# A change to a kernel

A Trainium2 kernel in raw Bass. Each change is traced through the code before it is run; then its result is given, and at the end why.

## The inputs

From the reference program:

~~~python
kernel_name = 'mk_gnn_ffn_d4_gnn_r32_e4e3f5'
~~~

The reference program's inputs, by name, type and shape:

~~~text
x: float32 [625, 768]
src: int32 [20000]
dst: int32 [20000]
edge_type_3: int32 [20000]
L0_gnn_W1s: float32 [768, 768]
L0_gnn_b1s: float32 [768]
L0_gnn_W1d: float32 [768, 768]
L0_gnn_b1d: float32 [768]
L0_gnn_attn1: float32 [8, 96]
L0_gnn_ln1_w: float32 [768]
L0_gnn_ln1_b: float32 [768]
L0_gnn_Wos: float32 [768, 768]
L0_gnn_bos: float32 [768]
L0_gnn_Wod: float32 [768, 768]
L0_gnn_bod: float32 [768]
L0_gnn_attno: float32 [1, 768]
L0_gnn_lno_w: float32 [768]
L0_gnn_lno_b: float32 [768]
L0_ffn_ln_w: float32 [768]
L0_ffn_w_router: float32 [768, 16]
L0_ffn_wi: float32 [16, 768, 96]
L0_ffn_wo: float32 [16, 96, 768]
L1_gnn_W1: float32 [1024, 768]
L1_gnn_att_src1: float32 [8, 128]
L1_gnn_att_dst1: float32 [8, 128]
L1_gnn_b1: float32 [1024]
L1_gnn_W2: float32 [768, 1024]
L1_gnn_att_src2: float32 [1, 768]
L1_gnn_att_dst2: float32 [1, 768]
L1_gnn_b2: float32 [768]
L1_ffn_w1: float32 [96, 768]
L1_ffn_b1: float32 [96]
L1_ffn_alpha_w1: float32 [96]
L1_ffn_alpha_a1: float32 [768]
L1_ffn_w2: float32 [768, 96]
L1_ffn_b2: float32 [768]
L1_ffn_alpha_w2: float32 [768]
L1_ffn_alpha_a2: float32 [96]
L2_gnn_W1: float32 [3, 768, 768]
L2_gnn_q1: float32 [768, 4]
L2_gnn_k1: float32 [768, 4]
L2_gnn_b1: float32 [768]
L2_gnn_W2: float32 [3, 768, 768]
L2_gnn_q2: float32 [768, 1]
L2_gnn_k2: float32 [768, 1]
L2_gnn_b2: float32 [768]
L2_ffn_gate_w: float32 [32, 768]
L2_ffn_W1: float32 [32, 768, 64]
L2_ffn_b1: float32 [32, 64]
L2_ffn_W2: float32 [32, 64, 64]
L2_ffn_b2: float32 [32, 64]
L2_ffn_W3: float32 [32, 64, 256]
L2_ffn_b3: float32 [32, 256]
L2_ffn_Wl: float32 [32, 256, 768]
L2_ffn_bl: float32 [32, 768]
L3_gnn_W1: float32 [768, 768]
L3_gnn_b1: float32 [768]
L3_gnn_W2: float32 [768, 768]
L3_gnn_b2: float32 [768]
L3_ffn_router_w: float32 [768, 8]
L3_ffn_w_gate: float32 [8, 768, 768]
L3_ffn_w_up: float32 [8, 768, 768]
L3_ffn_w_down: float32 [8, 768, 768]
L3_ffn_ws_gate: float32 [768, 96]
L3_ffn_ws_up: float32 [768, 96]
L3_ffn_ws_down: float32 [96, 768]
L3_ffn_sg_w: float32 [768, 1]
L3_ffn_sg_b: float32 [1]
~~~

## The kernel

This version passes the check below. Parts that the changes do not touch are left out, as marked.

~~~python
from contextlib import ExitStack, contextmanager
import concourse.bass as bass
from concourse import mybir
ALU = mybir.AluOpType
ACT = mybir.ActivationFunctionType
F32 = mybir.dt.float32
F16 = mybir.dt.float16
BF16 = mybir.dt.bfloat16
I32 = mybir.dt.int32
U32 = mybir.dt.uint32
AX_X = mybir.AxisListType.X
P = 128
NODES = 625
T = (NODES + P - 1) // P
NP = T * P
LAST = NODES - (T - 1) * P
D = 768
KD = D // P
EDGES = 20000
ET = 160
# ... lines 21 to 25 left out
    def __init__(self, sem, credit=CREDIT):
        self.sem, self.base = sem, credit
    def at(self, n):
        return self.base + n
    def close(self, n):
        self.base += n
class Steps:
    def __init__(self, engine, counter):
        self.engine, self.counter, self.first, self.k = engine, counter, counter.base, 0
    def then(self, instruction):
        instruction.then_inc(self.counter.sem, 1)
        self.k += 1
        self.engine.wait_ge(self.counter.sem, self.first + self.k)
    def mark(self, instruction):
        instruction.then_inc(self.counter.sem, 1)
        self.k += 1
        return self.first + self.k
    def await_(self, value):
        self.engine.wait_ge(self.counter.sem, value)
    def done(self):
        self.counter.base = self.first + self.k
    @contextmanager
    def loop(self, start, end, per):
        self.done()
        base = self.counter.base
        with self.engine.Fori(start, end) as i:
            self.first, self.k = base + (i - start) * per, 0
            yield i
            assert self.k == per, (self.k, per)
        self.first, self.k = base + (end - start) * per, 0
COUNTERS = [
# ... lines 57 to 61 left out
    "score_ready", "waited", "copied",
    "grid_a", "grid_b", "grid_used", "sum_ready", "last_sum_ready", "sum_used", "max_ready", "probs_ready", "probs_used",
    "turned", "turned_saved", "mixed", "mixed_saved",
    "elu_ready", "elu_done", "streamed_a", "streamed_b", "stream_used", "gate_rows_a", "gate_rows_b",
    "hidden_ready", "hidden_done", "hidden_used", "second_ready", "second_done",
    "cleared", "hidden_turned", "hidden_saved", "gate_ready", "up_ready", "silu_ready", "down_ready", "made_ready",
    "first_expert", "rows_loaded_b",
    "counts_out", "coef_loaded", "turned_loaded", "merged_ready", "merged_placed", "zeros_out",
]
POOL_DMA_COUNTERS = [f"pair_{j}" for j in range(8)] + ["scattered", "bias_out", "sent", "fetched", "made_out", "made_out_b"]
class Memory:
    pass
def scratch(nc, m, ctx):
    m.stage += 1
    stage = m.stage
    return lambda name, shape, dt: ctx.enter_context(nc.sbuf_tensor(f"{name}_{stage}", shape, dt))
def setup(nc, m, g, one):
    x, src, dst, etype = (g[k] for k in ("x", "src", "dst", "edge_type_3"))
    m.zeros = one("zeros", [P, 800], F32)
    m.clearing = 0
    m.merged = {v.key: one(f"merged_{v.key}", [P, len(v.turned), v.kk, v.columns], F32)
                for stage in ("edges_1", "edges_2") for v in score_vectors(g, stage)}
    m.ident = one("ident", [P, P], F32)
    m.after = one("after", [P, P], F32)
    m.iota16 = one("iota16", [P, NP], F16)
    m.X = one("X", [P, T, D], F32)
    m.H = one("H", [P, T, D], F32)
    m.HT = one("HT", [P, KD, NP], F32)
    m.eps5 = one("eps5", [P, 1], F32)
    m.eps6 = one("eps6", [P, 1], F32)
    m.from_row = one("from_row", [P, ET], U32)
    m.to_row = one("to_row", [P, ET], U32)
    m.cell = one("cell", [P, ET], U32)
    m.counted = one("counted", [P, 3, ET], F32)
    m.minus_to = one("minus_to", [P, ET], F32)
# ... lines 97 to 100 left out
    with ExitStack() as ctx:
        sb = scratch(nc, m, ctx)
# ... lines 103 to 111 left out
        clear, loaded, const = m.c["cleared"], m.c["loaded"], m.c["constants"]
        with nc.Block() as block:
            @block.sync
            def _(sp):
                for name in COUNTERS:
                    sp.sem_inc(m.c[name].sem, CREDIT)
                for k, end in enumerate((src, dst, etype)):
                    sp.dma_start(ends[:, k, :], end).then_inc(loaded.sem, 16)
                sp.dma_start(m.X[:, 0:T - 1, :], x[0:(T - 1) * P].rearrange("(t p) d -> p t d", p=P)).then_inc(loaded.sem, 16)
                sp.wait_ge(clear.sem, clear.at(2))
                sp.dma_start(m.X[0:LAST, T - 1, :], x[(T - 1) * P:NODES]).then_inc(loaded.sem, 16)
            @block.gpsimd
            def _(pool):
                nc.gpsimd.memset(m.X[:, T - 1, :], 0.0).then_inc(clear.sem, 1)
                nc.gpsimd.memset(m.zeros[:], 0.0).then_inc(clear.sem, 1)
# ... lines 127 to 158 left out
class LogCounts:
# ... lines 160 to 165 left out
        self.logs, self.logged, self.ready, self.stored = (m.c[k] for k in ("logs_ready", "logs_done", "log_made", "logs_out"))
    def sync(self, sp):
        rows = lambda a: a.rearrange("(t p) s -> p t s", p=P)
        def store(n):
            sp.wait_ge(self.ready.sem, self.ready.at(n + 1))
            sp.dma_start(rows(self.m.logs[self.relations[n]]), self.count[:, n % 2]).then_inc(self.stored.sem, 16)
# ... lines 172 to 179 left out
    def vector(self, dve, steps, n):
# ... lines 181 to 185 left out
        dve.sem_inc(self.logs.sem, 1)
        dve.wait_ge(self.logged.sem, self.logged.at(n + 1))
        steps.then(vector.tensor_tensor(count, count, mask, ALU.add))
        dve.sem_inc(self.ready.sem, 1)
    def scalar(self, act):
        for n in range(len(self.relations)):
            act.wait_ge(self.logs.sem, self.logs.at(n + 1))
            self.nc.scalar.activation(self.count[:, n % 2], self.count[:, n % 2], ACT.Ln, bias=self.m.zero[:]).then_inc(self.logged.sem, 1)
    def close(self):
        n = len(self.relations)
        self.loads[0].close(16 * ((n + 1) // 2)), self.loads[1].close(16 * (n // 2))
        self.logs.close(n), self.logged.close(n), self.ready.close(n), self.stored.close(16 * n)
def log_counts(nc, m, relation):
    with ExitStack() as ctx:
        logs = LogCounts(nc, m, scratch(nc, m, ctx), [relation])
        with nc.Block() as block:
            @block.sync
            def _(sp):
                logs.sync(sp)
            @block.vector
            def _(dve):
                steps = Steps(dve, m.c["dve_step"])
                logs.vector(dve, steps, 0)
                steps.done()
            @block.scalar
# ... lines 211 to 217 stand in the diff
        mean = sb("mean", [P, T, 2], F32)
        dev = sb("dev", [P, T], F32)
        rdev = sb("rdev", [P, T], F32)
        affine = sb("affine", [P, 2, D], F32) if scale is not None else None
        var_ready, dev_ready, ready, params = (m.c[k] for k in ("variance_ready", "deviation_ready", "rows_ready", "params"))
        with nc.Block() as block:
            @block.sync
            def _(sp):
                if scale is not None:
                    sp.dma_start(affine[:, 0], scale.partition_broadcast(P)).then_inc(params.sem, 16)
# ... lines 228 to 241 stand in the diff
                for t in range(T):
                    for h in range(2):
                        ins = nc.vector.bn_stats(stats[:, t, h], src[:, t, h * 384:(h + 1) * 384])
                steps.then(ins)
                for t in range(T):
                    ins = nc.vector.bn_aggr(mean[:, t], stats[:, t].rearrange("p a b -> p (a b)"))
# ... lines 248 to 250 left out
                if scale is not None:
                    dve.wait_ge(params.sem, params.at(32))
                for t in range(T):
                    ins = nc.vector.tensor_scalar(dst[:, t], src[:, t], mean[:, t, 0:1], rdev[:, t:t + 1],
                                                  ALU.subtract, ALU.mult)
                    if scale is not None:
                        steps.then(ins)
                        steps.then(nc.vector.tensor_tensor(dst[:, t], dst[:, t], affine[:, 0], ALU.mult))
                        ins = nc.vector.tensor_tensor(dst[:, t], dst[:, t], affine[:, 1], ALU.add)
                    if onto is not None:
                        steps.then(ins)
                        ins = nc.vector.tensor_tensor(onto[:, t], onto[:, t], dst[:, t], ALU.add)
# ... lines 263 to 269 left out
            def _(act):
                act.wait_ge(var_ready.sem, var_ready.at(1))
                nc.scalar.activation(dev[:], mean[:, :, 1], ACT.Sqrt, bias=eps[:]).then_inc(dev_ready.sem, 1)
# ... lines 273 to 279 left out
    ready, turned, saved = m.c["rows_ready"], m.c["transposed"], m.c["columns_ready"]
# ... lines 281 to 288 left out
def save_turned(nc, m, act, columns):
    turned, saved = m.c["transposed"], m.c["columns_ready"]
    nk = columns.shape[1]
    for t in range(T):
        act.wait_ge(turned.sem, turned.at(t + 1))
        for k0 in range(0, nk, 4):
            n = min(4, nk - k0)
            src = m.psum[:, 2 * (t % 2) + k0 // 4, 0:n * P].rearrange("p (k c) -> p k c", k=n)
# ... lines 297 to 301 left out
    def __init__(self, key, turned, vectors, r=P, own=False, factor=1.0):
        self.key, self.turned, self.r, self.own, self.factor = key, turned, r, own, factor
# ... lines 304 to 306 left out
        self.columns = self.n * self.chunks if own else self.n
# ... lines 308 to 315 left out
class Merger:
    BANK = 7
# ... lines 318 to 329 left out
    def load(self, sp):
        for v in self.groups:
            at = 0
            for vector in v.vectors:
                with self.nc.allow_non_contiguous_dma("a few thousand numbers"):
                    sp.dma_start(self.coef[v.key][:, :, at:at + vector.shape[1]], vector.rearrange("(j r) n -> r j n", r=v.r)).then_inc(self.coef_in.sem, 16)
# ... lines 336 to 344 left out
    def product(self, pe, n, k):
        v, _ = self.items[n]
        at = sum(u.kk * u.columns for u, _ in self.items[:n]) + k * v.columns
# ... lines 348 to 351 left out
        for c in range(v.chunks):
            first = at + (c * v.n if v.own else 0)
# ... lines 354 to 357 left out
    def empty_bank(self, dve):
        dve.wait_ge(self.ready.sem, self.ready.at(len(self.items)))
        at = 0
        for v, k in self.items:
            src = self.m.psum[:, self.BANK, at:at + v.kk * v.columns].rearrange("p (k n) -> p k n", k=v.kk)
            self.nc.vector.tensor_scalar(self.m.merged[v.key][:, k], src, v.factor, None, ALU.mult)
            at += v.kk * v.columns
    def close(self):
        self.coef_in.close(16 * self.loads), self.turned_in.close(16 * self.chunks_loaded), self.ready.close(len(self.items))
class Job:
    def __init__(self, weights, rows, bias=None, scale=None, merged=None, vector=None, heads=0, scores=None, order="p n -> p n", sizes={}, bias_by=None,
                 to_dram=None):
        self.weights, self.rows, self.bias, self.scale, self.merged = weights, rows, bias, scale, merged
        self.scores, self.order, self.sizes, self.vector, self.heads = scores, order, sizes, vector, heads
        self.bias_by, self.to_dram = bias_by, to_dram
class Projection:
    def __init__(self, nc, m, sb, jobs, loads=()):
        self.nc, self.m, self.jobs, self.loads = nc, m, jobs, loads
        rows, self.width = jobs[0].weights.shape
# ... lines 377 to 379 left out
        self.extra = job.heads if job.merged is None else job.merged.shape[2]
# ... lines 381 to 389 left out
        sp.dma_start(self.weights[:, j % 2, :, 0:self.width], job.weights.rearrange("(k p) f -> p k f", p=P)).then_inc(c.sem, 16)
        if job.bias is not None:
            sp.dma_start(self.bias[:, j % 2], job.bias.partition_broadcast(P)).then_inc(c.sem, 16)
    def start(self, sp):
        for to, source in self.loads:
            sp.dma_start(to, source).then_inc(self.m.c["coef_loaded"].sem, 16)
# ... lines 396 to 402 stand in the diff
        w = width // parts
        ranges = [(c * w, (c + 1) * w) for c in range(parts)]
        if extra == 0:
            score_bank = score_at = None
        elif w + extra <= 512:
# ... lines 408 to 414 left out
        per = 16 if bias is None else 32
        J = len(jobs)
        stores = 0
        with nc.Block() as block:
            @block.sync
            def _(sp):
# ... lines 421 to 426 stand in the diff
                    self.load(sp, j)
                for j, job in enumerate(jobs):
                    if job.to_dram is not None:
                        for t in range(T):
                            sp.wait_ge(saved.sem, saved.at(j * T + t + 1))
                            sp.dma_start(job.to_dram[t * P:(t + 1) * P], job.rows[:, t]).then_inc(stored.sem, 16)
# ... lines 433 to 435 left out
                if logs is not None:
                    logs.sync(sp)
            if logs is not None:
                @block.scalar
                def _(act):
                    logs.scalar(act)
            @block.tensor
            def _(pe):
                for j in range(J):
# ... lines 445 to 456 left out
                    pe.sem_inc(used.sem, 1)
            @block.vector
            def _(dve):
# ... lines 460 to 464 left out
                def merge_rows(j, k):
                    dve.wait_ge(load[j % 2].sem, load[j % 2].at(per * (j // 2 + 1)))
                    dve.wait_ge(coef_in.sem, coef_in.at(16 * len(self.loads)))
                    last = weights[:, j % 2, k, width:width + extra]
# ... lines 469 to 471 left out
                    if k == kk - 1:
                        dve.sem_inc(placed.sem, 1)
# ... lines 474 to 479 left out
                for j, job in enumerate(jobs):
# ... lines 481 to 488 left out
                    for t in range(T):
# ... lines 490 to 497 left out
                        src = m.psum[:, bank:bank + parts, 0:w]
# ... lines 499 to 505 left out
                        if extra:
                            src = m.psum[:, bank + score_bank, score_at:score_at + extra].rearrange(job.order, **job.sizes)
                            if job.bias_by is not None:
                                ins = nc.vector.tensor_tensor(job.scores(t), src, self.bias_score[:].rearrange(job.order, **job.sizes), ALU.add)
                            else:
                                ins = nc.vector.tensor_copy(job.scores(t), src)
                        ins.then_inc(saved.sem, 1)
                        if logs is not None and u < len(logs.relations):
                            logs.vector(dve, steps, u)
# ... lines 515 to 520 left out
        if logs is not None:
            logs.close()
        if extra:
            placed.close(J)
def edge_scores(nc, m, coef, heads, grid, passes, saves, vectors, spare):
    W = D + heads
    U = 8
    from_dram = m.from_dram[heads]
    to_dram = m.to_dram[heads]
    with ExitStack() as ctx:
        sb = scratch(nc, m, ctx)
        low = sb("low", [P, D], F32)
# ... lines 533 to 539 stand in the diff
        part = sb("part", [P, 2, heads], F32)
        C = len(passes)
        HOTS = 4
        distance = sb("distance", [P, 2, NP], F16)
        to_hot = sb("to_hot", [P, HOTS, NP], BF16)
        from_hot = sb("from_hot", [P, HOTS, NP], BF16)
        counts = sb("counts", [P, T, NP], F32)
        counts2 = m.HT[:, 0:T]
        rest = spare[:, :, 0:NP]
        far, counts_out = m.c["distance_step"], m.c["counts_out"]
# ... lines 550 to 560 stand in the diff
            return m.psum[:, T + t // 4, (t % 4) * P:(t % 4 + 1) * P]
# ... lines 562 to 599 stand in the diff
                steps = Steps(dve, m.c["dve_step"])
                def turns(start, end, n_pass):
                    with steps.loop(start, end, (3 if heads > 1 else 2) * U) as i:
                        reduced = None
                        for j in range(U):
                            z, w = summed[:, j % 2], work[:, j % 2]
                            dve.wait_ge(landed[j].sem, landed[j].at(32 * i + 32))
                            dve.wait_ge(scored.sem, scored.at(U * i + j - 1))
                            added = steps.mark(nc.vector.tensor_tensor(z, source_rows[:, j], target_rows[:, j], ALU.add))
                            for c in range(C):
                                q = C * (U * i + j) + c
                                tile = q - n_pass * ET
                                dve.wait_ge(hots_used.sem, hots_used.at(q - HOTS + 1))
                                nc.vector.tensor_scalar(from_hot[:, (C * j + c) % HOTS], m.iota16[:], m.counted[:, passes[n_pass], bass.ds(tile, 1)],
# ... lines 614 to 627 left out
                def finish(j, reduced):
                    steps.await_(reduced)
                    nc.vector.tensor_tensor(score[:, j], part[:, j % 2], summed[:, j % 2, D:W], ALU.add).then_inc(scored.sem, 1)
                steps.then(nc.vector.tensor_scalar(low[:], coef[:], 0.8, None, ALU.mult))
                def save_counts(n_pass, to):
# ... lines 633 to 635 left out
                    nc.vector.tensor_copy(to[:, 4, 512:NP], narrow(4)).then_inc(emptied.sem, 1)
# ... lines 637 to 647 left out
            def _(act):
                def turns(start, end, n_pass):
                    with act.Fori(start, end) as i:
                        for j in range(U * C):
                            q = C * U * i + j
                            tile = q - n_pass * ET
                            act.wait_ge(far.sem, far.at(2 * q - 2))
                            nc.scalar.activation(distance[:, j % 2], m.iota16[:], ACT.Abs, bias=m.minus_to[:, bass.ds(tile, 1)]).then_inc(far.sem, 1)
                            act.wait_ge(hots_used.sem, hots_used.at(q - HOTS + 1))
                            act.wait_ge(far.sem, far.at(2 * q + 1))
                            nc.scalar.activation(to_hot[:, j % HOTS], distance[:, j % 2], ACT.Relu, bias=m.ones[:, 0:1], scale=-1.0).then_inc(to_ready.sem, 1)
                            act.sem_inc(far.sem, 1)
# ... lines 660 to 662 left out
            def _(pe):
# ... lines 664 to 672 left out
                for n_pass in range(C):
# ... lines 674 to 680 left out
                    pieces = merger.pieces[n_pass * len(merger.pieces) // C:(n_pass + 1) * len(merger.pieces) // C]
                    for part, (start, end) in enumerate(zip(cuts, cuts[1:])):
                        with pe.Fori(start, end) as i:
# ... lines 684 to 688 left out
                    for j in range(HOTS):
                        product(q + ET - HOTS + j, j, last=(j == HOTS - 1))
                    pe.wait_ge(hots_used.sem, hots_used.at(q + ET))
                    pe.sem_inc(counted.sem, 1)
            @block.sync
            def _(sp):
                rows = lambda k: m.counts[k].rearrange("(t p) s -> p t s", p=P)
                if C == 2:
                    sp.dma_start(rest, rows(3)).then_inc(params.sem, 16)
                merger.load(sp)
                for k, to in enumerate(saves):
                    sp.wait_ge(emptied.sem, emptied.at(k + 1))
                    sp.dma_start(rows(to), (counts[:], counts2, rest)[k]).then_inc(counts_out.sem, 16)
# ... lines 702 to 708 stand in the diff
            m.c["zeros_out"].close(16 * m.clearing)
        if C == 2:
            params.close(16)
def attend(nc, m, relations, heads, width, values, out, grid=None, broad=None, near=None, logs=()):
    R, Hn = relations, heads
    parts = (width + 511) // 512
# ... lines 715 to 720 left out
    with ExitStack() as ctx:
        sb = scratch(nc, m, ctx)
        log = sb("log_t", [P, 2, R, NP], F32)
        cells = sb("cells", [P, 2, NP, Hn], F32) if grid is not None else None
        total = sb("sum_t", [P, 2, R, NP], F32)
        score = sb("score_t", [P, 2, R, NP], F32)
# ... lines 727 to 730 left out
        turned = sb("turned_t", [P, 2, R, NP], F32)
        with nc.Block() as block:
            @block.sync
            def _(sp):
                for t in range(T):
# ... lines 736 to 739 left out
                    for r in range(R):
                        sp.dma_start(log[:, t % 2, r], m.logs[logs[r]][rows]).then_inc(c.sem, 16)
                    if grid is not None:
                        sp.dma_start(cells[:, t % 2], grid.rearrange("(d s) h -> d s h", s=NP)[rows]).then_inc(c.sem, 16)
# ... lines 744 to 757 left out
            def _(dve):
                steps = Steps(dve, m.c["dve_step"])
                def scores(t, h):
# ... lines 761 to 780 left out
                    if grid is None:
                        dve.sem_inc(s_used.sem, 1)
                    if h == Hn - 1:
                        dve.sem_inc(g_used.sem, 1)
                    if R > 1:
                        steps.then(nc.vector.tensor_reduce(top[:, s, R:R + 1], top[:, s, 0:R], AX_X, ALU.max))
                    last = top[:, s, R:R + 1] if R > 1 else top[:, s, 0:1]
                    nc.vector.tensor_scalar(top[:, s, R + 1:R + 2], last, -1.0, None, ALU.mult).then_inc(x_ready.sem, 1)
                def save(t, h):
# ... lines 790 to 799 left out
                    if parts == 1:
                        src, dst = m.psum[:, 4 + 2 * s, 0:w], out[:, t, h * w:(h + 1) * w]
                    else:
                        src = m.psum[:, 4 + 2 * s:6 + 2 * s, 0:w]
                        dst = out[:, t, 0:width].rearrange("p (c w) -> p c w", c=parts)
                    nc.vector.tensor_scalar(dst, src, share[:, s, 1:2], None, ALU.mult).then_inc(o_saved.sem, 1)
                units = [(t, h) for t in range(T) for h in range(Hn)]
                LAG = 3
# ... lines 808 to 855 left out
            def _(pe):
                def turn(u):
                    pe.wait_ge(p_ready.sem, p_ready.at(u + 1))
                    for r in range(R):
                        v = u * R + r
                        if v >= 2:
                            pe.wait_ge(t_saved.sem, t_saved.at(v - 1))
                        for c in range(T):
                            b = 2 * (v % 2) + c // 4
                            ins = nc.tensor.transpose(m.psum[:, b, (c % 4) * P:(c % 4 + 1) * P], probs[:, u % 2, r, c * P:(c + 1) * P],
                                                      m.ident[:])
                        ins.then_inc(t_ready.sem, 1)
                    pe.wait_ge(t_ready.sem, t_ready.at((u + 1) * R))
                    pe.sem_inc(p_used.sem, 1)
# ... lines 870 to 886 left out
        U = T * Hn
        per = (R + (grid is not None)) * 16
# ... lines 889 to 895 left out
def elu_rows(nc, m, rows, bias=None, plus=None, turned=None, ahead=None):
    e_ready, e_done, params, ready = (m.c[k] for k in ("elu_ready", "elu_done", "params", "rows_ready"))
    with ExitStack() as ctx:
        sb = scratch(nc, m, ctx)
        low = sb("low_part", [P, T, D], F32)
        row = sb("row", [P, D], F32)
        with nc.Block() as block:
            @block.sync
            def _(sp):
                if bias is not None:
                    sp.dma_start(row[:], bias.partition_broadcast(P)).then_inc(params.sem, 16)
# ... lines 907 to 941 left out
        if bias is not None:
            params.close(16)
def gat_v2_block(nc, m, g):
    with ExitStack() as ctx:
        sb = scratch(nc, m, ctx)
# ... lines 947 to 953 stand in the diff
        for layer, (heads, names) in enumerate(((8, ("W1s", "b1s", "W1d", "b1d", "attn1")), (1, ("Wos", "bos", "Wod", "bod", "attno")))):
            attn = g["L0_gnn_" + names[4]]
            with ExitStack() as inner:
                sb1 = scratch(nc, m, inner)
                fs = sb1("fs", [P, T, D + heads], F32)
                coef = sb1("attn_row", [P, D], F32)
                loads = ((coef[:], attn.rearrange("h c -> (h c)").partition_broadcast(P)),)
                with ExitStack() as products:
                    sb2 = scratch(nc, m, products)
                    fd = sb2("fd", [P, T, D + heads], F32)
                    jobs = [Job(g["L0_gnn_" + w], rows, bias=g["L0_gnn_" + b], merged=m.merged["L0_2"][:, k] if layer else None, vector=coef, heads=heads,
                                scores=lambda t, rows=rows: rows[:, t, D:D + heads], bias_by=coef, to_dram=dram)
# ... lines 966 to 972 stand in the diff
                if layer == 0:
                    log_counts(nc, m, 3)
                attend(nc, m, 1, heads, D // heads, [fs], out, grid=grid, logs=(3,))
        elu_rows(nc, m, out)
        normalise(nc, m, out, m.H, m.eps5, g["L0_gnn_lno_w"], g["L0_gnn_lno_b"], onto=m.X)
def first_largest(nc, steps, values, work, top, chosen, rank):
    n = values.shape[2]
    shape = [P, T, n]
    ranks = rank[:, 0:n].unsqueeze(1).to_broadcast(shape)
    steps.then(nc.vector.tensor_reduce(top[:, :, 0], values, AX_X, ALU.max))
    steps.then(nc.vector.tensor_tensor(work, values, top[:, :, 0:1].to_broadcast(shape), ALU.is_lt))
    steps.then(nc.vector.scalar_tensor_tensor(work, work, float(n), ranks, ALU.mult, ALU.add))
    steps.then(nc.vector.tensor_reduce(top[:, :, 1], work, AX_X, ALU.min))
    steps.then(nc.vector.tensor_tensor(chosen, ranks, top[:, :, 1:2].to_broadcast(shape), ALU.is_equal))
def switch_block(nc, m, g):
    E, F, CAP = 16, 96, 64
    normalise(nc, m, m.X, m.H, m.eps5)
    with ExitStack() as ctx:
        sb = scratch(nc, m, ctx)
# ... lines 992 to 1001 left out
        with ExitStack() as inner:
            sb2 = scratch(nc, m, inner)
            row = sb2("ln_w", [P, D], F32)
# ... lines 1005 to 1007 left out
            with nc.Block() as block:
                @block.sync
                def _(sp):
                    sp.dma_start(row[:], g["L0_ffn_ln_w"].partition_broadcast(P)).then_inc(params.sem, 16)
# ... lines 1012 to 1015 left out
                def _(dve):
# ... lines 1017 to 1020 left out
                    dve.sem_inc(v_ready.sem, 1)
# ... lines 1022 to 1024 left out
                    for t in range(T):
                        nc.vector.scalar_tensor_tensor(N[:, t], m.H[:, t], dev[:, t:t + 1], row[:], ALU.mult, ALU.mult).then_inc(ready.sem, 1)
# ... lines 1027 to 1031 left out
                def _(act):
                    act.wait_ge(v_ready.sem, v_ready.at(1))
                    nc.scalar.activation(dev[:], square[:], ACT.Sqrt, bias=m.eps6[:], scale=1.0 / D).then_inc(d_ready.sem, 1)
# ... lines 1035 to 1037 left out
        with ExitStack() as inner:
# ... lines 1039 to 1042 left out
            slot = sb2("slot", [P, T], F32)
            top = sb2("top", [P, T, 2], F32)
            e_ready, e_done, o_ready = m.c["elu_ready"], m.c["elu_done"], m.c["mixed"]
            with nc.Block() as block:
                @block.vector
                def _(dve):
# ... lines 1049 to 1051 left out
                    dve.sem_inc(ready.sem, 1)
                    do(nc.vector.tensor_tensor(power[:], logits[:], top[:, :, 0:1].to_broadcast([P, T, E]), ALU.subtract))
                    dve.sem_inc(e_ready.sem, 1)
# ... lines 1055 to 1088 left out
def switch_experts(nc, m, N, chance, passed, send, fetch, wi, wo, E, F, CAP):
    assert 2 * CAP == P
    Q = E // 2
    load_in, load_out, sent, fetched = (m.c[k] for k in ("streamed_a", "streamed_b", "sent", "fetched"))
# ... lines 1093 to 1096 left out
    with ExitStack() as ctx:
        sb = scratch(nc, m, ctx)
        rows = sb("rows", [P, 2, D], F32)
        columns = sb("columns", [P, 2, KD, P], F32)
# ... lines 1101 to 1105 left out
        with nc.Block() as block:
            @block.gpsimd
            def _(pool):
                for t in range(T):
                    nc.gpsimd.indirect_dma_start(
                        out=m.tokens, out_offset=bass.IndirectOffsetOnAxis(ap=send[:, t:t + 1], axis=0),
                        in_=N[:, t], in_offset=None).then_inc(sent.sem, 16)
                pool.wait_ge(sent.sem, sent.at(16 * T))
                pool.sem_inc(all_sent.sem, 1)
                for q in range(Q):
                    pool.wait_ge(y_saved.sem, y_saved.at(q + 1))
                    pool.sem_inc(m.c["waited"].sem, 1)
                    pool.dma_start(m.made[q * P:(q + 1) * P], made[:, q % 2]).then_inc(y_out[q % 2].sem, 16)
                for slot in y_out:
                    pool.wait_ge(slot.sem, slot.at(16 * Q // 2))
                pool.sem_inc(m.c["waited"].sem, 1)
                for t in range(T):
                    nc.gpsimd.indirect_dma_start(
                        out=got[:, t], out_offset=None, in_=m.made[0:E * CAP],
                        in_offset=bass.IndirectOffsetOnAxis(ap=fetch[:, t:t + 1], axis=0)).then_inc(fetched.sem, 16)
                pool.wait_ge(fetched.sem, fetched.at(16 * T))
                pool.sem_inc(got_ready.sem, 1)
            @block.sync
            def _(sp):
                sp.wait_ge(all_sent.sem, all_sent.at(1))
                for q in range(Q):
                    if q >= 2:
                        sp.wait_ge(x_turned.sem, x_turned.at(q - 1))
                    sp.dma_start(rows[:, q % 2], m.tokens[q * P:(q + 1) * P]).then_inc(x_in[q % 2].sem, 16)
            @block.tensor
            def _(pe):
                def turn(q):
                    pe.wait_ge(x_in[q % 2].sem, x_in[q % 2].at(16 * (q // 2 + 1)))
                    if q:
                        pe.wait_ge(x_saved.sem, x_saved.at(q))
                    for k in range(KD):
                        ins = nc.tensor.transpose(m.psum[:, k // 3, (k % 3) * P:(k % 3 + 1) * P], rows[:, q % 2, k * P:(k + 1) * P], m.ident[:])
                    ins.then_inc(x_turned.sem, 1)
                def first(q):
# ... lines 1145 to 1185 left out
            def _(dve):
                steps = Steps(dve, m.c["dve_step"])
                def save_columns(q):
# ... lines 1189 to 1191 left out
                    nc.vector.tensor_copy(columns[:, q % 2].rearrange("p (c k) n -> p c (k n)", c=2), m.psum[:, 0:2, 0:384]).then_inc(x_saved.sem, 1)
# ... lines 1193 to 1220 left out
        for slot in x_in + y_out:
# ... lines 1222 to 1225 left out
def spread(nc, m, rows, n, broad):
    total = rows.shape[2]
    t_ready, t_saved, o_ready, o_saved, ready = (m.c[k] for k in ("turned", "turned_saved", "mixed", "mixed_saved", "rows_ready"))
    with ExitStack() as ctx:
        sb = scratch(nc, m, ctx)
        pick = sb("pick", [total, n, P], F32)
        turned = sb("turned_s", [total, NP], F32)
        with nc.Block() as block:
            @block.vector
            def _(dve):
                nc.vector.tensor_copy(pick[:], m.ident[0:total, 0:n].unsqueeze(2).to_broadcast([total, n, P])).then_inc(ready.sem, 1)
# ... lines 1237 to 1261 left out
def finish_rows(nc, m, rows, bias, turned=None, relu=False, onto=None, ahead=None):
    width = rows.shape[2]
    params, ready = m.c["params"], m.c["rows_ready"]
    with ExitStack() as ctx:
        sb = scratch(nc, m, ctx)
        row = sb("row", [P, width], F32)
        with nc.Block() as block:
            @block.sync
            def _(sp):
                sp.dma_start(row[:], bias.partition_broadcast(P)).then_inc(params.sem, 16)
# ... lines 1272 to 1295 left out
def gat_block(nc, m, g):
    def scored(layer, sb, values, scores):
# ... lines 1298 to 1300 left out
    with ExitStack() as ctx:
        sb = scratch(nc, m, ctx)
        columns = sb("columns", [P, 8, NP], F32)
        out = sb("out", [P, T, 1024], F32)
        with ExitStack() as inner:
# ... lines 1306 to 1308 left out
            with ExitStack() as product:
                projection = scored(1, scratch(nc, m, product), values, scores)
# ... lines 1311 to 1318 left out
        with ExitStack() as product:
            projection = scored(2, scratch(nc, m, product), values, scores)
# ... lines 1321 to 1330 left out
def quant_block(nc, m, g):
    F = 96
    normalise(nc, m, m.X, m.H, m.eps5)
    with ExitStack() as ctx:
        sb = scratch(nc, m, ctx)
# ... lines 1336 to 1357 left out
        column = lambda a: a.rearrange("(h o) -> h o", o=1)
        with nc.Block() as block:
            @block.sync
            def _(sp):
# ... lines 1362 to 1365 left out
                for to, of in loads:
                    sp.dma_start(to, of).then_inc(params.sem, 16)
# ... lines 1368 to 1370 left out
            def _(dve):
# ... lines 1372 to 1384 left out
                dve.sem_inc(q_ready.sem, 1)
                for t in range(T):
                    quantise(nc, steps, (rest[:, t], rest[:, t]), m.H[:, t], mean[:, 2:3]).then_inc(ready.sem, 1)
                steps.then(nc.vector.tensor_tensor(aw1c[:], aw1c[:], mean[0:F, 0:1], ALU.mult))
                steps.then(nc.vector.tensor_scalar(aw2[:], aw2[:], mean[:, 1:2], None, ALU.mult))
                dve.sem_inc(q_ready.sem, 1)
# ... lines 1391 to 1393 left out
                for t in range(T):
# ... lines 1395 to 1398 left out
                    dve.sem_inc(s_done.sem, 1)
# ... lines 1400 to 1428 left out
            def _(act):
# ... lines 1430 to 1437 left out
                nc.scalar.activation(hid[:].rearrange("p (c n) -> p c n", c=2), m.psum[0:F, 0:2, 0:HALF], ACT.Gelu,
                                     bias=b1c[:], scale=aw1c[:]).then_inc(h_done.sem, 1)
        params.close(16 * 9), ready.close(T), q_ready.close(2), close_turn(m, 1), w_turned.close(1), w_saved.close(1)
        h_ready.close(1), h_done.close(2), s_ready.close(T), s_done.close(T)
def rgat_block(nc, m, g):
    R = 3
    for layer, heads in ((1, 4), (2, 1)):
        W = g[f"L2_gnn_W{layer}"]
        with ExitStack() as ctx:
# ... lines 1447 to 1449 left out
            with ExitStack() as product:
# ... lines 1451 to 1453 left out
                projection = Projection(nc, m, sb2, jobs)
# ... lines 1455 to 1463 left out
def top_two(nc, m, logits, E, eps, gates_dram, ahead):
# ... lines 1465 to 1467 left out
    with ExitStack() as ctx:
        sb = scratch(nc, m, ctx)
        shape = [P, T, E]
        work, first, second, prob = (sb(k, shape, F32) for k in ("work", "first", "second", "prob"))
# ... lines 1472 to 1475 left out
        with nc.Block() as block:
            @block.vector
            def _(dve):
# ... lines 1479 to 1481 left out
                dve.sem_inc(e_ready.sem, 1)
# ... lines 1483 to 1495 left out
                dve.sem_inc(ready.sem, 1)
# ... lines 1497 to 1517 left out
def deep_experts_block(nc, m, g):
    E, HID = 32, 64
    PAIRS = E // 2
    gates_dram = m.gates32
    with ExitStack() as ctx:
        sb = scratch(nc, m, ctx)
# ... lines 1524 to 1534 left out
        def load_large(sp, p, s):
            for to, name in ((w1[:, s].rearrange("p k f -> p (k f)"), "W1"), (w3[:, s].rearrange("p e k f -> p (e k f)"), "W3"),
                             (wl[:, s].rearrange("p e k f -> p (e k f)"), "Wl")):
                sp.dma_start(to, g["L2_ffn_" + name][bass.ds(p, 1)].rearrange("o p f -> (o p) f")).then_inc(load[s].sem, 16)
        def load_small(sp, p, s):
            for h in range(2):
                half = slice(h * HID, (h + 1) * HID)
                sp.dma_start(w2[half, s, half], g["L2_ffn_W2"][bass.ds(p, 1), half].rearrange("o p f -> (o p) f")).then_inc(load[s].sem, 16)
# ... lines 1543 to 1559 left out
        with ExitStack() as inner:
# ... lines 1561 to 1564 left out
            first = sb1("first", [P, 2, NP], F32)
            second = sb1("second", [P, 2, NP], F32)
            row = sb1("row", [HID + 1, 2, D], F32)
            with nc.Block() as block:
                @block.sync
                def _(sp):
# ... lines 1571 to 1575 left out
                    waited = m.c["waited"]
# ... lines 1577 to 1646 left out
                            pool.sem_inc(m.c["waited"].sem, 1)
# ... lines 1648 to 1657 left out
        with nc.Block() as block:
# ... lines 1659 to 1672 left out
            def _(pe):
                for t in range(T):
                    if t >= 2:
                        pe.wait_ge(o_saved.sem, o_saved.at(t - 1))
                    cols = slice(t * P, (t + 1) * P)
# ... lines 1678 to 1686 left out
def gcn_block(nc, m, g):
    with ExitStack() as ctx:
        sb = scratch(nc, m, ctx)
# ... lines 1690 to 1693 left out
        row = sb("row", [P, 2, D], F32)
        params, ready, v_ready, d_ready = (m.c[k] for k in ("params", "rows_ready", "variance_ready", "deviation_ready"))
        projections = [Projection(nc, m, scratch(nc, m, ctx), [Job(g[f"L3_gnn_W{layer}"], values, scale=root)]) for layer in (1, 2)]
        normalise(nc, m, m.X, m.H, m.eps5, turned=m.HT, ahead=projections[0])
# ... lines 1698 to 1727 left out
        for layer in (1, 2):
# ... lines 1729 to 1772 left out
def route_two(nc, m, g, logits, E, mix, share1, share2, alpha, send, fetch, plan, weights):
    NT = tiles_bound(E)
    shape = [P, T, E]
    e_ready, e_done, ready, o_ready = (m.c[k] for k in ("elu_ready", "elu_done", "rows_ready", "mixed"))
    with ExitStack() as ctx:
        sb = scratch(nc, m, ctx)
        work, first, second, prob, chosen, place = (sb(k, shape, F32) for k in ("work", "first", "second", "prob", "chosen", "place"))
# ... lines 1780 to 1871 left out
def gated_experts_block(nc, m, g, out):
    E, HS = 8, 96
    NT = tiles_bound(E)
    with ExitStack() as ctx:
        sb = scratch(nc, m, ctx)
# ... lines 1877 to 1890 left out
        with ExitStack() as inner:
            got = scratch(nc, m, inner)("got", [P, T, 2, D], F32)
            fetched, added, stored = ([m.c[f"pair_{t}"] for t in range(T)], m.c["rows_ready"], m.c["stored"])
            with nc.Block() as block:
                @block.gpsimd
                def _(pool):
                    for t in range(T):
                        for k in range(2):
                            nc.gpsimd.indirect_dma_start(
                                out=got[:, t, k], out_offset=None, in_=m.made,
                                in_offset=bass.IndirectOffsetOnAxis(ap=fetch[:, k, t:t + 1], axis=0)).then_inc(fetched[t].sem, 16)
# ... lines 1902 to 1926 left out
def send_and_share(nc, m, g, send, alpha, HS):
    params, g_ready, s_ready, p_ready, d_ready, d_done = (
        m.c[k] for k in ("params", "hidden_ready", "hidden_done", "hidden_used", "second_ready", "second_done"))
    sent = m.c["sent"]
    with ExitStack() as ctx:
        sb = scratch(nc, m, ctx)
# ... lines 1933 to 1983 left out
def expert_tiles(nc, m, g, plan, NT, weights_of_tile):
    gate, up, down = weights_of_tile
# ... lines 1986 to 1989 left out
    y_out, waited, early = m.c["made_out"], m.c["waited"], m.c["first_expert"]
    with ExitStack() as ctx:
        sb = scratch(nc, m, ctx)
        rows = sb("token_rows", [P, D], F32)
        columns = sb("token_columns", [P, KD, P], F32)
# ... lines 1995 to 1999 left out
        with nc.Block() as block:
            @block.sync
            def _(sp):
                def after(counter, n):
                    sp.wait_ge(counter.sem, n)
                    sp.sem_inc(waited.sem, 1)
# ... lines 2006 to 2025 left out
            def _(pe):
                def turn(source, first_bank):
                    for k in range(KD):
                        ins = nc.tensor.transpose(m.psum[:, first_bank + k // 3, (k % 3) * P:(k % 3 + 1) * P], source[:, k * P:(k + 1) * P], m.ident[:])
                    return ins
# ... lines 2031 to 2106 left out
def gnn_ffn_kernel(nc, g, out):
    m = Memory()
    m.stage = 0
    with ExitStack() as ctx:
# ... lines 2111 to 2114 left out
        m.grid = nc.dram_tensor("grid", (NP * NP, 8), F32).ap()
        m.grid1 = nc.dram_tensor("grid1", (NP * NP, 1), F32).ap()
        m.logs = nc.dram_tensor("log_counts", (4, NP, NP), F32).ap()
        m.counts = nc.dram_tensor("counts", (4, NP, NP), F32).ap()
        m.from_dram = {h: nc.dram_tensor(f"from_rows_{h}", (NP, D + h), F32).ap() for h in (8, 1)}
        m.to_dram = {h: nc.dram_tensor(f"to_rows_{h}", (NP, D + h), F32).ap() for h in (8, 1)}
        m.gates32 = nc.dram_tensor("gates_32", (32, NP), F32).ap()
        m.tokens = nc.dram_tensor("tokens", ((tiles_bound(8) + 1) * P, D), F32).ap()
# ... lines 2123 to 2163 left out
~~~

## The check

Each version is built for the chip and then run in the instruction-level simulator with its race detector on. The run must end, and the outputs must be finite and agree with the reference within bounds. A version can fail by a data race, a semaphore race, a deadlock, NaN or inf, wrong values, a read of memory that it has not written, or a refusal by the build. The simulator fills memory that was never written with NaN and refuses most reads of bytes that still belong to an earlier tile. The race detector takes semaphore waits and drains, with what follows from them, as order. Queue order serves between TensorE's matmuls and transposes, except in the row-tile case below; on another engine it does not order a compute instruction's write after an earlier compute instruction's read, whatever the distance. It also counts as data races, when nothing orders them, two engines on one PSUM bank and 32-partition quadrant, reads included; two matmuls from different row tiles of one tiling mode into one bank and quadrant; and two Pool instructions in which different Q7 cores both read or both write the same 16 partitions, the cores being counted from each operand's start partition. A wait on an engine's compute instruction covers its earlier compute instructions. Most reads of SBUF or PSUM bytes last written under another tensor's name are refused, padding included.

## Change 1, to the kernel above

~~~diff
--- before.py
+++ after.py
@@ -211,7 +211,7 @@
             def _(act):
                 logs.scalar(act)
         logs.close()
-def normalise(nc, m, src, dst, eps, scale=None, shift=None, turned=None, ahead=None, clear=False, onto=None):
+def normalise(nc, m, src, dst, eps, scale=None, shift=None, turned=None, ahead=None, onto=None):
     with ExitStack() as ctx:
         sb = scratch(nc, m, ctx)
         stats = sb("stats", [P, T, 2, 6], F32)
@@ -228,14 +228,6 @@
                     sp.dma_start(affine[:, 1], shift.partition_broadcast(P)).then_inc(params.sem, 16)
                 if ahead is not None:
                     ahead.start(sp)
-                if clear:
-                    for table in (m.grid, m.grid1, m.tokens):
-                        table = table.rearrange("(p r) h -> p (r h)", p=P)
-                        n = max(n for n in range(1, m.zeros.shape[1] + 1) if table.shape[1] % n == 0)
-                        for k in range(0, table.shape[1], 8 * n):
-                            to = table[:, k:min(k + 8 * n, table.shape[1])].rearrange("p (r n) -> p r n", n=n)
-                            sp.dma_start(to, m.zeros[:, 0:n].unsqueeze(1).to_broadcast(list(to.shape))).then_inc(m.c["zeros_out"].sem, 16)
-                            m.clearing += 1
             @block.vector
             def _(dve):
                 steps = Steps(dve, m.c["dve_step"])
@@ -396,7 +388,16 @@
         for j in range(self.slots):
             self.load(sp, j)
         self.started = True
-    def run(self, columns, logs=None):
+    def clear_tables(self, sp):
+        m = self.m
+        for table in (m.grid, m.grid1, m.tokens):
+            table = table.rearrange("(p r) h -> p (r h)", p=P)
+            n = max(n for n in range(1, m.zeros.shape[1] + 1) if table.shape[1] % n == 0)
+            for k in range(0, table.shape[1], 8 * n):
+                to = table[:, k:min(k + 8 * n, table.shape[1])].rearrange("p (r n) -> p r n", n=n)
+                sp.dma_start(to, m.zeros[:, 0:n].unsqueeze(1).to_broadcast(list(to.shape))).then_inc(m.c["zeros_out"].sem, 16)
+                m.clearing += 1
+    def run(self, columns, logs=None, clear=False):
         nc, m, jobs, weights, bias, load = self.nc, self.m, self.jobs, self.weights, self.bias, self.counters
         kk, width, extra = self.kk, self.width, self.extra
         parts = (width + 511) // 512
@@ -421,6 +422,8 @@
                 nonlocal stores
                 if not self.started:
                     self.start(sp)
+                if clear:
+                    self.clear_tables(sp)
                 for j in range(2, J):
                     sp.wait_ge(used.sem, used.at(j - 1))
                     sp.wait_ge(saved.sem, saved.at((j - 1) * T))
@@ -533,7 +536,6 @@
         summed = sb("summed", [P, 2, W], F32)
         work = sb("work", [P, 2, D], F32)
         params = m.c["params"]
-        rows_of = sb("rows_of", [P, 2, 3, U], U32)
         source_rows = sb("source_rows", [P, U, W], F32)
         target_rows = sb("target_rows", [P, U, W], F32)
         score = sb("score", [P, U, heads], F32)
@@ -550,11 +552,10 @@
         merger = Merger(nc, m, sb, vectors)
         landed = [m.c[f"pair_{j}"] for j in range(U)]
         scored, scattered = m.c["score_ready"], m.c["scattered"]
-        waited, copied = m.c["waited"], m.c["copied"]
         to_ready, from_ready, hots_used, counted, emptied = (
             m.c[k] for k in ("targets_ready", "sources_ready", "onehots_used", "counts_final", "counts_saved"))
         TURNS = ET // U
-        SCATTER = 5
+        LAG = 5
         def wide(t):
             return m.psum[:, t, :]
         def narrow(t):
@@ -562,38 +563,26 @@
         with nc.Block() as block:
             @block.gpsimd
             def _(pool):
-                def after(counter, n):
-                    pool.wait_ge(counter.sem, n)
-                    pool.sem_inc(waited.sem, 1)
-                def turn(i, parity, first=False, last=False):
-                    if not last:
-                        cols = bass.ds(i * U, U)
-                        nc.gpsimd.tensor_copy(rows_of[:, parity, 0], m.from_row[:, cols])
-                        nc.gpsimd.tensor_copy(rows_of[:, parity, 1], m.to_row[:, cols])
-                        nc.gpsimd.tensor_copy(rows_of[:, parity, 2], m.cell[:, cols]).then_inc(copied.sem, 1)
-                        after(copied, copied.at(i + 1))
-                    for j in range(U):
-                        if not last:
-                            for to, table, column in ((source_rows, from_dram, 0), (target_rows, to_dram, 1)):
-                                nc.gpsimd.indirect_dma_start(
-                                    out=to[:, j], out_offset=None, in_=table,
-                                    in_offset=bass.IndirectOffsetOnAxis(ap=rows_of[:, parity, column, j:j + 1], axis=0)).then_inc(landed[j].sem, 16)
-                        same = j >= SCATTER
-                        if same and not last or not same and not first:
-                            k, q, n = (j - SCATTER) % U, parity if same else 1 - parity, i * U + j - SCATTER
-                            after(scored, scored.at(n + 1))
-                            after(scattered, scattered.at(16 * n))
-                            nc.gpsimd.indirect_dma_start(
-                                out=grid, out_offset=bass.IndirectOffsetOnAxis(ap=rows_of[:, q, 2, k:k + 1], axis=0),
-                                in_=score[:, k], in_offset=None).then_inc(scattered.sem, 16)
+                def gather(n):
+                    j = n % U
+                    for to, table, row in ((source_rows, from_dram, m.from_row), (target_rows, to_dram, m.to_row)):
+                        nc.gpsimd.indirect_dma_start(
+                            out=to[:, j], out_offset=None, in_=table,
+                            in_offset=bass.IndirectOffsetOnAxis(ap=row[:, n:n + 1], axis=0)).then_inc(landed[j].sem, 16)
+                def scatter(n):
+                    pool.wait_ge(scored.sem, scored.at(n + 1))
+                    if n:
+                        pool.wait_ge(scattered.sem, scattered.at(16 * n))
+                    nc.gpsimd.indirect_dma_start(
+                        out=grid, out_offset=bass.IndirectOffsetOnAxis(ap=m.cell[:, n:n + 1], axis=0),
+                        in_=score[:, n % U], in_offset=None).then_inc(scattered.sem, 16)
                 if heads > 1:
                     pool.wait_ge(m.c["zeros_out"].sem, m.c["zeros_out"].at(16 * m.clearing))
-                turn(0, 0, first=True)
-                with pool.Fori(0, TURNS // 2 - 1) as i:
-                    turn(2 * i + 1, 1)
-                    turn(2 * i + 2, 0)
-                turn(TURNS - 1, 1)
-                turn(TURNS, 0, last=True)
+                for n in range(ET + LAG):
+                    if n < ET:
+                        gather(n)
+                    if n >= LAG:
+                        scatter(n - LAG)
                 pool.wait_ge(scattered.sem, scattered.at(16 * ET))
             @block.vector
             def _(dve):
@@ -702,7 +691,8 @@
                 sp.wait_ge(counts_out.sem, counts_out.at(16 * len(saves)))
         for c in landed:
             c.close(32 * TURNS)
-        scored.close(ET), scattered.close(16 * ET), copied.close(TURNS), far.close(2 * C * ET)
+        scattered.close(16 * ET)
+        scored.close(ET), far.close(2 * C * ET)
         to_ready.close(C * ET), from_ready.close(C * ET), hots_used.close(C * ET), counted.close(C), emptied.close(len(saves))
         counts_out.close(16 * len(saves)), merger.close()
         if heads > 1:
@@ -947,7 +937,7 @@
         out = sb("out_rows", [P, T, D], F32)
         def before(projection):
             if projection.jobs[0].rows.shape[2] == D + 8:
-                normalise(nc, m, m.X, m.H, m.eps5, turned=m.HT, ahead=projection, clear=True)
+                normalise(nc, m, m.X, m.H, m.eps5, turned=m.HT, ahead=projection)
             else:
                 elu_rows(nc, m, out, plus=m.H)
                 normalise(nc, m, out, m.H, m.eps5, g["L0_gnn_ln1_w"], g["L0_gnn_ln1_b"], turned=m.HT, ahead=projection)
@@ -966,7 +956,7 @@
                             for k, (w, b, rows, dram) in enumerate(((names[0], names[1], fs, m.from_dram[heads]), (names[2], names[3], fd, m.to_dram[heads])))]
                     projection = Projection(nc, m, sb2, jobs, loads)
                     before(projection)
-                    projection.run(m.HT)
+                    projection.run(m.HT, clear=(layer == 0))
                 grid = m.grid if heads == 8 else m.grid1
                 passes, saves = ((0,), (3,)) if layer == 0 else ((1, 2), (0, 1, 2))
                 edge_scores(nc, m, coef, heads, grid, passes, saves, score_vectors(g, f"edges_{layer + 1}"), out)
~~~

### Trace

1. The hunks in order.
   - `normalise` loses `clear` and the SP loop that zeroes `m.grid`, `m.grid1` and `m.tokens`.
   - `Projection` gains `clear_tables(sp)` with that loop, and `run` gains `clear=False`.
   - `run`'s SP body calls it after `self.start`, using semaphore `zeros_out` and buffer `m.zeros`.
   - `edge_scores` loses SBUF `rows_of`, the names `waited` and `copied`, and renames `SCATTER` to `LAG`.
   - The Pool body becomes a static loop of `gather(n)` and `scatter(n - LAG)`, touching `source_rows`, `target_rows`, `score`, `grid`, `landed`, `scored`, `scattered`, and index columns from `m.from_row`, `m.to_row` and `m.cell`.
   - `copied.close(TURNS)` goes.
   - `gat_v2_block` drops `clear=True` from `normalise` and passes `clear=(layer == 0)` to `run`.

2. Clearing, count. `m.grid` is 640·640 rows of 8, so 25600 numbers per partition; n = 800 divides it, and steps of 6400 give 4 DMAs. `m.grid1` gives 3200 per partition, so 1 DMA. `m.tokens` depends on `tiles_bound(8)`, whose lines are left out, but the formula is unchanged. Each DMA adds 16 and one to `m.clearing`. Is the Python count final when it is used? `projection.run(m.HT, clear=(layer == 0))` stands before `edge_scores(...)`, whose Pool body builds `zeros_out.at(16 * m.clearing)`. The count is final, and the waited value is the full total, so no partial completion can meet it.

3. Clearing, order. The source `m.zeros` is written by the Pool memset in `setup`, two blocks earlier. SP there also waits `clear.at(2)`, which covers that memset. The target `m.grid` is next written by the first layer's scatters, behind the Pool wait on `zeros_out`. `m.grid1` is scattered in layer 1, where `heads > 1` is false and no wait is made. Does anything order it? Pool passed the total of all the clears in layer 0, and those same-engine instructions precede layer 1. `m.tokens` is used in later blocks, after the same wait. `if heads > 1: m.c["zeros_out"].close(16 * m.clearing)` still runs once.

4. Clearing on SP inside `run`. `ahead=projection` calls `start`, which sets `self.started = True`, so only the clears precede the rest. With two jobs, `range(2, J)` is empty. Next come stores to `job.to_dram` that wait on `saved`. The clears wait on nothing, so SP cannot block on them. They write other DRAM tensors than `from_rows_8` and `to_rows_8`. In layer 1, `clear` is False.

5. Index operands. Before, Pool copied 8 columns of U32 into `rows_of`; now the DMA names `row[:, n:n + 1]`, a [128, 1] U32 slice of a [P, ET] tile. n runs from 0 to 159 for gathers, and `scatter(n - LAG)` covers 0 to 159 because n ends at 164. All are within ET = 160. Who writes these bytes? The printed kernel already read the same tensors with `tensor_copy` at this place, so their values existed before the block; their writers in `setup` are left out. No printed line in `edge_scores` writes them. Dropping the copies also leaves the wait on `copied` with nothing left to guard.

6. First trips. n = 0 to 4: gathers only, into slots 0 to 4. n = 5: gather into slot 5, then scatter(0): wait `scored.at(1)`, no wait on `scattered`, scatter `score[:, 0]`. The old code waited `scattered.at(0)` there, which is already met by base, so `if n` loses nothing. n = 6: gather slot 6, then wait `scored.at(2)` and `scattered.at(16)`.

7. Middle trip, slot reuse. Gather 8 overwrites `source_rows[:, 0]` and `target_rows[:, 0]`, read by DVE's `added` for edge tile 0. Just before it, scatter(2) waited `scored.at(3)`. The DVE instruction that raises that count comes after `added` of tile 0, and a wait on it covers earlier DVE instructions. In general gather n follows `scored.at(n - 5)`, meaning tile n - 6 is scored and tile n - 8 has been read. The distance of two is what the old order gave as well: gather of tile n, then scatter of tile n - 5.

8. `score` reuse. DVE rewrites `score[:, 0]` for tile 8 while scatter 0 may still read it? DVE first needs `landed[0].at(64)`, hence gather 8, issued after Pool waited `scattered.at(32)` in scatter(2). That count says scatters 0 and 1 have landed. The path Pool wait, gather, `landed`, DVE wait orders the write.

9. Counting on shared semaphores. `landed[j]` takes two DMAs per trip, 32 in all, and DVE waits `at(32 * i + 32)`. The next trip's two DMAs are issued only after `scored` of tile n + 2, which follows DVE's wait for trip i. The Trainium skill page on DMA warns that two in-flight DMAs on one semaphore can fill each other's count; here the wait asks for the sum of both, and no third is in flight. `scattered` has at most one scatter in flight, because scatter n waits 16·n before issuing. Two scatters to `grid` are therefore ordered too. The final value is 160·16 = 2560, matched by the last wait and `close(16 * ET)`; `landed` ends at 32·20, matched by `close(32 * TURNS)`.

10. Last trips and progress. n = 159 gathers slot 7 and scatters 154; n = 160 to 164 scatters 155 to 159. Can Pool and DVE block each other? Pool needs tile n - 5 scored after gathering tile n. The DVE body waits `landed[j]` and `scored.at(U * i + j - 1)`; the call that places `finish` is left out. `reduced` is carried within a turn, and Pool runs five tiles ahead, the same lead as before. The changed code adds no wait to DVE, so the cycle of dependencies is unchanged.

11. Removed `waited` increments. The old `after` put `pool.sem_inc(waited.sem, 1)` between each wait and the scatter, as `switch_experts` does. Does the order rest on it? No printed line waits on `waited`. The wait itself stands ahead of the DMA on Pool's own stream, and the Trainium skill's DMA page says the issuing sequencer makes the wait before dispatch. Two waits in a row before a DMA also stand in `Projection.run` on SP. The skill does not say that an increment is required between a wait and a Pool-issued DMA. A little doubt stays about how the builder carries two adjacent waits onto an indirect DMA.

12. Space and closes. `rows_of` frees 192 bytes per partition and nothing is added. `copied` gets no increment here and no close, so its base stays consistent. `pair_*`, `scattered` and `scored` keep their totals.

13. Weighing. No fault was found. The riskiest new access is `gather(8)` onto slot 0, closed by `pool.wait_ge(scored.sem, scored.at(n + 1))` in scatter(2). The moved clearing is closed by the Pool wait on `zeros_out`. The leftover risk is the plain wait before an indirect DMA. The forecast is a pass.

Verdict before the run: it passes the check (chance of passing: 79 in 100).

### Result

The version passed the check. It also gave the right result on a Trainium2 chip.

## Why change 1 passed

A near version failed with a data race:

~~~text
RaceCondition: Single-core race (core 0)
WRITE(grid) without proper synchronization with prior op WRITE(grid) that updates scattered_a to 16, but this WRITE only waited on scattered_a >= 0. Both are SDMA packets (numbered per (queue, engine) ring, over the whole run, in the order their producers registered them): prior is packet #12 on SWDGE queue 0 (qPoolDynamic) engine 15; current is packet #15 on SWDGE queue 0 (qPoolDynamic) engine 15: same ring (engine 15), but no packet from #12 up to (not including) #15 carries DMB or WB, and a bit on the later packet itself orders nothing before it. Remedy: DMB or WB on the earlier packet (or  [cut]
[cut]
~~~

From that version to this one:

~~~diff
--- before.py
+++ after.py
@@ -69,5 +69,5 @@
     "counts_out", "coef_loaded", "turned_loaded", "merged_ready", "merged_placed", "zeros_out",
 ]
-POOL_DMA_COUNTERS = [f"pair_{j}" for j in range(8)] + ["scattered_a", "scattered_b", "bias_out", "sent", "fetched", "made_out", "made_out_b"]
+POOL_DMA_COUNTERS = [f"pair_{j}" for j in range(8)] + ["scattered", "bias_out", "sent", "fetched", "made_out", "made_out_b"]
 class Memory:
     pass
@@ -552,5 +552,5 @@
         merger = Merger(nc, m, sb, vectors)
         landed = [m.c[f"pair_{j}"] for j in range(U)]
-        scored, scattered = m.c["score_ready"], (m.c["scattered_a"], m.c["scattered_b"])
+        scored, scattered = m.c["score_ready"], m.c["scattered"]
         to_ready, from_ready, hots_used, counted, emptied = (
             m.c[k] for k in ("targets_ready", "sources_ready", "onehots_used", "counts_final", "counts_saved"))
@@ -572,9 +572,9 @@
                 def scatter(n):
                     pool.wait_ge(scored.sem, scored.at(n + 1))
-                    if n >= 2:
-                        pool.wait_ge(scattered[n % 2].sem, scattered[n % 2].at(16 * (n // 2)))
+                    if n:
+                        pool.wait_ge(scattered.sem, scattered.at(16 * n))
                     nc.gpsimd.indirect_dma_start(
                         out=grid, out_offset=bass.IndirectOffsetOnAxis(ap=m.cell[:, n:n + 1], axis=0),
-                        in_=score[:, n % U], in_offset=None).then_inc(scattered[n % 2].sem, 16)
+                        in_=score[:, n % U], in_offset=None).then_inc(scattered.sem, 16)
                 if heads > 1:
                     pool.wait_ge(m.c["zeros_out"].sem, m.c["zeros_out"].at(16 * m.clearing))
@@ -584,6 +584,5 @@
                     if n >= LAG:
                         scatter(n - LAG)
-                for slot in scattered:
-                    pool.wait_ge(slot.sem, slot.at(16 * ET // 2))
+                pool.wait_ge(scattered.sem, scattered.at(16 * ET))
             @block.vector
             def _(dve):
@@ -693,6 +692,5 @@
         for c in landed:
             c.close(32 * TURNS)
-        for c in scattered:
-            c.close(16 * ET // 2)
+        scattered.close(16 * ET)
         scored.close(ET), far.close(2 * C * ET)
         to_ready.close(C * ET), from_ready.close(C * ET), hots_used.close(C * ET), counted.close(C), emptied.close(len(saves))
~~~

The easiest place to break is two scatters into `grid` in flight together. Each `scatter(n)` is an indirect DMA whose target rows come from `m.cell`, and two scatters can name the same row. The passing version keeps one in flight: `pool.wait_ge(scattered.sem, scattered.at(16 * n))` precedes scatter n, and each scatter adds 16 to the one counter, so n full completions are required.

The near version split the counter by `n % 2` and waited only `if n >= 2`, for `16 * (n // 2)`. Scatter 1 then had no wait on scatter 0. The message fits: the prior write to `grid` "updates scattered_a to 16", while the later one "only waited on scattered_a >= 0"; the pair is scatters 0 and 1, since scatter 2 waits for 16 on `scattered_a`, and packets #12 and #15 agree with twelve gathers before scatter 0 and two more before scatter 1. It also says that sharing the ring on engine 15 gives no order. The deciding rule, that two DMAs through one engine that write the same rows are unordered without the completion semaphore, is in the Trainium skill's DMA page, and the message shows the missing order for this pair.

The other risk, slot reuse by `gather(n)`, is held by `scored.at(n - 5)`, waited in the preceding scatter. The moved clears are held by Pool's wait on `zeros_out`.

The trace in hindsight. The forecast was right. Step 9 decided it: scatter n waits 16·n on one counter, so scatters to `grid` are ordered, which is exactly what the near version lacked.

Step 7 holds in "`scored.at(n - 5)`, meaning tile n - 6 is scored": gather n follows scatter n - 6, which waited `scored.at(n - 5)`, so the tile is n - 6, and its own example, gather 8 after "`scored.at(3)`" from scatter(2), agrees; 

Steps 2, 5 and 10 rested partly on left-out lines: `tiles_bound`, the index writers, and the placing of `finish`. The pass settles step 11's doubt about plain waits before an indirect DMA, in the simulator and, by the reported run, on the chip.

To carry over. When Pool scatters that can write the same rows of one DRAM table are reissued under new semaphores, check that each waits for the full completion of the one before; the same queue or ring does not order two such writes.
